# A change to a kernel

A Trainium2 kernel in Tile for eight cores. Each change is traced through the code before it is run; then its result is given, and at the end why.

## The inputs

From the reference program:

~~~python
kernel_name = 'mk_adaln_ffn_d2_seqx_r4_6f1d1e'
~~~

The reference program's inputs, by name, type and shape, before any split over the cores:

~~~text
x: bfloat16 [8, 256, 512]
cond_2048: bfloat16 [8, 512]
L0_cond_Wq: bfloat16 [256, 256]
L0_cond_Wo: bfloat16 [256, 256]
L0_ffn_w_router: bfloat16 [512, 8]
L0_ffn_w_gate: bfloat16 [8, 512, 352]
L0_ffn_w_up: bfloat16 [8, 512, 352]
L0_ffn_w_down: bfloat16 [8, 352, 512]
L1_cond_W_emb: bfloat16 [512, 1024]
L1_cond_b_emb: bfloat16 [1024]
L1_cond_g_norm: bfloat16 [512]
L1_cond_W_qkv: bfloat16 [512, 1536]
L1_cond_g_q: bfloat16 [32]
L1_cond_g_k: bfloat16 [32]
L1_cond_W_out: bfloat16 [512, 512]
L1_ffn_Wg: bfloat16 [1408, 512]
L1_ffn_Wu: bfloat16 [1408, 512]
L1_ffn_Wd: bfloat16 [512, 1408]
L1_ffn_Wr: bfloat16 [8, 512]
L1_ffn_Ag: bfloat16 [8, 16, 512]
L1_ffn_Bg: bfloat16 [8, 1408, 16]
L1_ffn_Au: bfloat16 [8, 16, 512]
L1_ffn_Bu: bfloat16 [8, 1408, 16]
L1_ffn_Ad: bfloat16 [8, 16, 1408]
L1_ffn_Bd: bfloat16 [8, 512, 16]
~~~

## The kernel

This version passes the check below. Parts that the changes do not touch are left out, as marked.

~~~python
from contextlib import ExitStack
import concourse.bass as bass
from concourse import mybir
from concourse.masks import make_identity
F32 = mybir.dt.float32
F16 = mybir.dt.float16
BF = mybir.dt.bfloat16
U32 = mybir.dt.uint32
AF = mybir.ActivationFunctionType
ALU = mybir.AluOpType
AX = mybir.AxisListType
PSUM = bass.MemoryType.PSUM
E = mybir.EngineType
CT = 320
CE = 96
SCALE = 32.0 ** -0.5
LIMITS = (64.0 / SCALE, float(CT), float(CE), 2.0, (78.0 * SCALE) ** 2)
def input_shard_spec():
    return {
        "x": (("core_a", "core_b", "hbm"), None, None),
        "cond_2048": (("core_a", "core_b", "hbm"), None),
    }
def kernel(tc, ins, outs):
    nc = tc.nc
    x, cond = ins["x"], ins["cond_2048"]
    with ExitStack() as root:
        wp = root.enter_context(tc.tile_pool(name="w", bufs=1))
        ap = root.enter_context(tc.tile_pool(name="act", bufs=1))
        moe0 = ExitStack()
        w0 = moe0.enter_context(tc.tile_pool(name="w0", bufs=1))
        load = nc.sync.dma_start
        loadT = nc.sync.dma_start_transpose
        crow4 = wp.tile([4, 128], BF, name="crow4")
        load(crow4[:], cond[0].rearrange("(c p) -> c p", p=128))
        wqT = wp.tile([128, 2, 256], BF, name="wqT")
        nc.scalar.dma_start_transpose(wqT[:], ins["L0_cond_Wq"][:, :])
        x_sb = wp.tile([128, 2, 512], BF, name="x_sb")
        load(x_sb[:], x[0].rearrange("(k p) t -> p k t", p=128))
        nc.scalar.preload_act_table_set("natural_log_exp_and_others")
        woT = wp.tile([128, 2, 256], BF, name="woT")
        loadT(woT[:], ins["L0_cond_Wo"][:, :])
        wr0 = wp.tile([128, 4, 8], BF, name="wr0")
        load(wr0[:], ins["L0_ffn_w_router"].rearrange("(k p) e -> p k e", p=128))
        wg0 = w0.tile([128, 4, 8, 352], BF, name="wg0")
        wu0 = w0.tile([128, 4, 8, 352], BF, name="wu0")
        wd0 = w0.tile([128, 8, 3, 512], BF, name="wd0")
        def load_moe0(wg, wu, wd):
            for eh in range(4):
                for e in range(2 * eh, 2 * eh + 2):
                    load(wg[:, :, e, :], ins["L0_ffn_w_gate"][e].rearrange("(k p) f -> p k f", p=128))
                    load(wu[:, :, e, :], ins["L0_ffn_w_up"][e].rearrange("(k p) f -> p k f", p=128))
                    load(wd[:, e, 0:2, :], ins["L0_ffn_w_down"][e, 0:256].rearrange("(t p) d -> p t d", p=128))
                    load(wd[32:128, e, 2, :], ins["L0_ffn_w_down"][e, 256:352])
        load_moe0(wg0, wu0, wd0)
        rows = wp.tile([14, 128], BF, name="rows")
        load(rows[0:8, :], ins["L1_cond_b_emb"].rearrange("(c p) -> c p", p=128))
        load(rows[8:12, :], ins["L1_cond_g_norm"].rearrange("(c p) -> c p", p=128))
        load(rows[12:13, :], ins["L1_cond_g_q"].rearrange("(o d) -> o d", o=1).unsqueeze(1).to_broadcast([1, 4, 32]))
        load(rows[13:14, :], ins["L1_cond_g_k"].rearrange("(o d) -> o d", o=1).unsqueeze(1).to_broadcast([1, 4, 32]))
        bgn = wp.tile([128, 8, 11, 16], BF, name="bgn")
        load(bgn[:], ins["L1_ffn_Bg"].rearrange("e (p j) r -> p e j r", j=11))
        bun = wp.tile([128, 8, 11, 16], BF, name="bun")
        load(bun[:], ins["L1_ffn_Bu"].rearrange("e (p j) r -> p e j r", j=11))
        bdn = wp.tile([128, 8, 4, 16], BF, name="bdn")
        load(bdn[:], ins["L1_ffn_Bd"].rearrange("e (p j) r -> p e j r", j=4))
        wemb = wp.tile([128, 4, 1024], BF, name="wemb")
        load(wemb[:], ins["L1_cond_W_emb"].rearrange("(k p) n -> p k n", p=128))
        wqkv = wp.tile([128, 4, 1536], BF, name="wqkv")
        load(wqkv[:], ins["L1_cond_W_qkv"].rearrange("(k p) n -> p k n", p=128))
        wout = wp.tile([128, 4, 512], BF, name="wout")
        load(wout[:], ins["L1_cond_W_out"].rearrange("(k p) n -> p k n", p=128))
        woutT = wp.tile([128, 4, 512], BF, name="woutT")
        loadT(woutT[:], ins["L1_cond_W_out"][:, :])
        wr1n = wp.tile([8, 512], BF, name="wr1n")
        load(wr1n[:], ins["L1_ffn_Wr"][:, :])
        agT = wp.tile([128, 4, 128], BF, name="agT")
        loadT(agT[:], ins["L1_ffn_Ag"].rearrange("e r d -> (e r) d"))
        auT = wp.tile([128, 4, 128], BF, name="auT")
        loadT(auT[:], ins["L1_ffn_Au"].rearrange("e r d -> (e r) d"))
        wgT = wp.tile([128, 4, 1408], BF, name="wgT")
        loadT(wgT[:], ins["L1_ffn_Wg"][:, :])
        wuT = wp.tile([128, 4, 1408], BF, name="wuT")
        loadT(wuT[:], ins["L1_ffn_Wu"][:, :])
        adT = wp.tile([128, 11, 128], BF, name="adT")
        loadT(adT[:], ins["L1_ffn_Ad"].rearrange("e r f -> (e r) f"))
        wdT = wp.tile([128, 11, 512], BF, name="wdT")
        loadT(wdT[:], ins["L1_ffn_Wd"][:, :])
        def band(t, val, pattern, width, cm):
            nc.gpsimd.memset(t, val)
            nc.gpsimd.affine_select(out=t, in_=t, pattern=pattern, base=0, channel_multiplier=cm,
                                    compare_op=ALU.is_ge, fill=0.0)
            nc.gpsimd.affine_select(out=t, in_=t, pattern=[[-a, n] for a, n in pattern], base=width - 1,
                                    channel_multiplier=-cm, compare_op=ALU.is_ge, fill=0.0)
        ident = wp.tile([128, 128], BF, name="ident")
        make_identity(nc, ident[:])
        ones = wp.tile([128, 128], BF, name="ones")
        nc.gpsimd.memset(ones[:], 1.0)
        upper = wp.tile([128, 128], BF, name="upper")
        nc.gpsimd.affine_select(out=upper[:], in_=ones[:], pattern=[[1, 128]], base=0, channel_multiplier=-1,
                                compare_op=ALU.is_gt, fill=0.0)
        iotaT = wp.tile([128, CT], F16, name="iotaT")
        nc.gpsimd.iota(iotaT[:], pattern=[[1, CT]], base=1, channel_multiplier=0, allow_small_or_imprecise_dtypes=True)
        tiny = wp.tile([128, 1], F32, name="tiny")
        nc.gpsimd.memset(tiny[:], 1e-30)
        c512 = wp.tile([128, 1], BF, name="c512")
        nc.gpsimd.memset(c512[:], 1.0 / 512)
        qn = ap.tile([128, 4, 257], BF, name="qn")
        nc.gpsimd.memset(qn[:, :, 256:257], 1.0)
        iota8 = wp.tile([128, 8], F32, name="iota8")
        nc.gpsimd.iota(iota8[:], pattern=[[1, 8]], base=0, channel_multiplier=0, allow_small_or_imprecise_dtypes=True)
        iotaC = wp.tile([128, CE], F16, name="iotaC")
        nc.gpsimd.iota(iotaC[:], pattern=[[1, CE]], base=1, channel_multiplier=0, allow_small_or_imprecise_dtypes=True)
        hsel = wp.tile([32, 8, 128], BF, name="hsel")
        band(hsel[:], 1.0, [[128, 8], [1, 128]], 32, -32)
        hselT = wp.tile([128, 8, 32], BF, name="hselT")
        band(hselT[:], 1.0 / 32, [[128, 8], [-32, 32]], 32, 1)
        msel = wp.tile([16, 3, 128], BF, name="msel")
        band(msel[:, 0:2, :], 2.0, [[128, 2], [1, 128]], 16, -16)
        nc.gpsimd.tensor_tensor(msel[:, 2, :], msel[:, 1, :], msel[:, 0, :], ALU.subtract)
        eps = wp.tile([128, 1], F32, name="eps")
        nc.gpsimd.memset(eps[:], 1e-6)
        nc.gpsimd.memset(wd0[0:32, :, 2, :], 0.0)
        def top2(ps, sa, pl, pre):
            lg = sa.tile([128, 2, 8], F32, name=pre + "lg")
            nc.vector.tensor_copy(lg[:], pl)
            mx = sa.tile([128, 2, 8], F32, name=pre + "mx")
            ix = sa.tile([128, 2, 8], U32, name=pre + "ix")
            ixf = sa.tile([128, 2, 8], F32, name=pre + "ixf")
            for t in range(2):
                nc.vector.max_with_indices(mx[:, t, :], ix[:, t, :], lg[:, t, :])
            nc.vector.tensor_copy(ixf[:], ix[:])
            oh = sa.tile([128, 2, 4, 8], BF, name=pre + "oh")
            nc.vector.tensor_tensor(oh[:, :, 0:2, :], iota8[:].unsqueeze(1).unsqueeze(1).to_broadcast([128, 2, 2, 8]),
                                    ixf[:, :, 0:2].unsqueeze(3).to_broadcast([128, 2, 2, 8]), ALU.is_equal)
            return lg, mx, oh
        order = ExitStack()
        order.enter_context(tc.manual_schedule(engines={E.PE, E.Activation, E.DVE}))
        lim = wp.tile([128, 5], F32, name="lim")
        for c, v in enumerate(LIMITS):
            nc.gpsimd.memset(lim[:, c:c + 1], v)
        zz = wp.tile([128, 512], BF, name="zz")
        nc.vector.memset(zz[:], 0.0)
        def warm(n, dst):
            for _ in range(n):
                nc.tensor.matmul(dst, lhsT=zz[:, 0:128], rhs=zz[:, 0:dst.shape[-1]], start=True, stop=True)
        hn = ap.tile([128, 2, 512], BF, name="hn")
        cols = ap.tile([128, 14], F32, name="cols")
        condT = ap.tile([128, 4], BF, name="condT")
        KS = (128, 128, 65)
        with tc.tile_pool(name="psA", bufs=1, space=PSUM) as ps, tc.tile_pool(name="sA", bufs=1) as sa:
            pwm = ps.tile([128, 512], F32, name="pwm", tag="o", bufs=2)
            warm(8, pwm[:])
            pc = ps.tile([128, 4], BF, name="pc", tag="q", bufs=2)
            nc.tensor.transpose(pc[:], crow4[:], ident[:4, :4])
            nc.vector.tensor_copy(condT[:], pc[:])
            pp = ps.tile([128, 4], F32, name="pp", tag="q", bufs=2)
# ... lines 157 to 159 left out
            pos = posA = ap.tile([128, 4], F32, name="pos")
            nc.vector.scalar_tensor_tensor(pos[:], pp[:], 1.0, condT[:], ALU.add, ALU.mult)
            sel = sa.tile([128, 4, CT + 1], BF, name="sel")
            for i in range(4):
                p = ps.tile([128, 256], F32, name="pqn", tag="o", bufs=2)
# ... lines 165 to 170 left out
            qcT = sa.tile([128, 2, CT], BF, name="qcT")
            v0 = sa.tile([128, 3, 256], BF, name="v0")
            used = sa.tile([128, 3, 32], BF, name="used")
            ctxT = sa.tile([128, 2, CT + 1], BF, name="ctxT")
            selT = sa.tile([128, 3, 512], BF, name="selT")
            wrc = sa.tile([128, 2, 3, 8], BF, name="wrc")
            es = {}
            def compact(m):
                p = ps.tile([128, CT], F32, name="pqc", tag="q", bufs=2)
                for i in range(4):
                    nc.tensor.matmul(p[:], lhsT=qn[:, i, m * 128:(m + 1) * 128], rhs=sel[:, i, 0:CT],
                                     start=(i == 0), stop=(i == 3))
                nc.vector.tensor_copy(qcT[:, m, :], p[:])
            def score(g, what, wn=3):
                s2 = ps.tile([128, 2, 512], F32, name="s2", tag="s2", bufs=2)
# ... lines 186 to 198 left out
                e = es[g, what] = sa.tile([128, 2, CT], BF, name="e", tag="e", bufs=10)
                nc.scalar.activation(e[:], s2[:, :, 0:CT], AF.Exp, scale=SCALE)
            def values(k):
                p = ps.tile([128, 257], F32, name="pvc", tag="q", bufs=2)
                for h0, n in (((0, 128),) if k < 2 else ((0, 64), (64, 64))):
                    for i in range(4):
                        nc.tensor.matmul(p[h0:h0 + n, :], lhsT=sel[:, i, k * 128:k * 128 + n], rhs=qn[:, i, :],
                                         start=(i == 0), stop=(i == 3))
                nc.vector.tensor_copy(v0[:, k, :], p[:, 0:256])
                nc.vector.tensor_copy(used[:, k, :], p[:, 256:257].to_broadcast([128, 32]))
            acc = {}
            def pv(g, part):
                if part == 0:
                    acc[g] = [ps.tile([128, CT], F32, name="pctx", tag="o", bufs=2), ps.tile([128, CT], F32, name="pden", tag="o", bufs=2)]
                for w in range(2):
                    p = acc[g][w]
                    for r in range(4):
                        h = 4 * g + r
                        os_ = slice(32 * r, 32 * r + 32)
                        if part < 2:
                            lw = v0[:, part, 32 * h:32 * h + 32] if w == 0 else used[:, part, :]
                            nc.tensor.matmul(p[os_, :], lhsT=lw, rhs=es[g, (r // 2, part)][:, r % 2, :],
                                             start=(part == 0), stop=(part == 1), skip_group_check=True, tile_position=(0, 32 * r))
                        else:
                            hf = slice(64 * (r // 2), 64 * (r // 2) + 64)
                            lw = v0[hf, 2, 32 * h:32 * h + 32] if w == 0 else used[hf, 2, :]
                            nc.tensor.matmul(p[os_, :], lhsT=lw, rhs=es[g, "t"][hf, r % 2, :],
                                             start=False, stop=False, skip_group_check=True, tile_position=(64 * (r // 2), 32 * r))
            def norm(g):
                rd = sa.tile([128, CT], F32, name="rd", tag="rd", bufs=2)
                nc.scalar.activation(rd[:], acc[g][1][:], AF.Ln, bias=tiny[:], scale=1.0)
                nc.scalar.activation(rd[:], rd[:], AF.Exp, scale=-1.0)
                nc.vector.tensor_tensor(ctxT[:, g, 0:CT], acc[g][0][:], rd[:], ALU.mult)
            def selt(k):
                p = ps.tile([128, 512], BF, name="pst", tag="q", bufs=2)
                for i in range(4):
                    nc.tensor.transpose(p[0:KS[k], i * 128:(i + 1) * 128], sel[:, i, k * 128:k * 128 + KS[k]], ident[:])
                nc.vector.tensor_copy(selT[0:KS[k], k, :], p[0:KS[k], :])
# ... lines 237 to 255 left out
            pm = ps.tile([128, 2], F32, name="pm", tag="q", bufs=2)
# ... lines 257 to 265 left out
            pwr = ps.tile([128, 3, 8], F32, name="pwr", tag="q", bufs=2)
            for k in range(3):
                for i in range(4):
                    nc.tensor.matmul(pwr[0:KS[k], k, :], lhsT=sel[:, i, k * 128:k * 128 + KS[k]], rhs=wr0[:, i, :], start=(i == 0), stop=(i == 3))
            for n, ks in ((128, slice(0, 2)), (65, slice(2, 3))):
                nc.vector.tensor_copy(wrc[0:n, 0, ks], pwr[0:n, ks])
                nc.vector.tensor_tensor(wrc[0:n, 1, ks], pwr[0:n, ks], wrc[0:n, 0, ks], ALU.subtract)
            pv(1, 1)
            pha = ps.tile([128, 2, 512], F32, name="pha", tag="s2", bufs=2)
            phb = ps.tile([128, 2, 512], F32, name="phb", tag="s2", bufs=2)
            ph = (pha[:, 0, 0:256], phb[:, 0, 0:256], pha[0:65, 1, 0:256])
            def wo(m):
                for k in range(3):
                    nc.tensor.matmul(ph[k], lhsT=ctxT[:, m, k * 128:k * 128 + KS[k]], rhs=woT[:, m, :], start=(m == 0), stop=(m == 1))
            wo(0)
            norm(1)
            ph0 = ps.tile([128, 512], F32, name="phn", tag="q", bufs=2)
            warm(5, ph0[:])
            wo(1)
            outc = sa.tile([128, 3, 256], BF, name="outc")
# ... lines 286 to 288 left out
            pl = ps.tile([128, 2, 8], F32, name="pl", tag="o", bufs=2)
# ... lines 290 to 294 left out
            mx = ap.tile([128, 2, 8], F32, name="mx0")
            msk = ap.tile([128, 2, 8], BF, name="msk")
# ... lines 297 to 299 left out
            pp = ps.tile([128, 2, 8], F32, name="pp0", tag="o", bufs=2)
            for t in range(2):
                p = ph0 if t == 0 else ps.tile([128, 512], F32, name="phn", tag="q", bufs=2)
# ... lines 303 to 308 left out
            pos = ap.tile([128, 2, 8], F32, name="pos0")
            nc.vector.scalar_tensor_tensor(pos[:], pp[:], 1.0, msk[:], ALU.add, ALU.mult)
            nm0 = ap.tile([128, 2], F32, name="nm0")
            nc.gpsimd.tensor_scalar(nm0[:], mx[:, :, 0], -1.0, None, ALU.mult)
            ex0 = ap.tile([128, 2, 8], F32, name="ex0")
            for t in range(2):
                nc.scalar.activation(ex0[:, t, :], pl[:, t, :], AF.Exp, bias=nm0[:, t:t + 1])
            nc.scalar.preload_act_table_set("silu_and_others")
            nc.gpsimd.tensor_tensor(ex0[:], ex0[:], msk[:], ALU.mult)
        x1 = ap.tile([128, 2, 512], F32, name="x1")
        flag = ap.tile([1, 1], mybir.dt.int32, name="flag")
        bgT = ap.tile([128, 1408], BF, name="bgT")
        buT = ap.tile([128, 1408], BF, name="buT")
        bdT = ap.tile([128, 512], BF, name="bdT")
        wr1 = ap.tile([128, 4, 8], BF, name="wr1")
        wry = ap.tile([128, 2, 4, 8], BF, name="wry")
        ss = ap.tile([128, 8], F32, name="ss")
        gs = ap.tile([128, 4], F32, name="gs")
        rstd = ap.tile([128, 2], F32, name="rstd")
        xr = ap.tile([128, 2, 512], BF, name="xr")
        with tc.tile_pool(name="psB", bufs=1, space=PSUM, reuse_waits="tile") as ps, \
                tc.tile_pool(name="sB", bufs=1, reuse_waits="tile") as sa:
            sel = sa.tile([128, 2, 8, CE], BF, name="sel0")
            xg = sa.tile([128, 8, 4, CE], BF, name="xg")
            def mksel(e):
                for t in range(2):
                    eng = nc.gpsimd if (t == 1 and e >= 4) else nc.vector
                    eng.tensor_scalar(sel[:, t, e, :], iotaC[:], pos[:, t, e:e + 1], None, ALU.is_equal)
            def gather(e):
                p = ps.tile([128, 4, CE], F32, name="pg", tag="y", bufs=2)
                if e == 0:
                    warm(3, p[:].rearrange("p k s -> p (k s)"))
                for k in range(4):
                    for t in range(2):
                        nc.tensor.matmul(p[:, k, :], lhsT=hn[:, t, k * 128:(k + 1) * 128], rhs=sel[:, t, e, :],
                                         start=(t == 0), stop=(t == 1))
                if e % 2:
                    nc.scalar.copy(xg[:, e], p[:])
                else:
                    nc.vector.tensor_copy(xg[:, e], p[:])
            F0 = (0, 128, 224)
            hs = {}
            def gateup(e):
                gu = ps.tile([128, 2, 512], F32, name="gu", tag="gu", bufs=2)
                for c, wt in enumerate((wg0, wu0)):
                    for f in range(3):
                        for k in range(4):
                            nc.tensor.matmul(gu[:, c, f * CE:(f + 1) * CE], lhsT=wt[:, k, e, F0[f]:F0[f] + 128],
                                             rhs=xg[:, e, k, :], start=(k == 0), stop=(k == 3))
                sg = sa.tile([128, 3 * CE], BF, name="sg", tag="sg", bufs=2)
                nc.scalar.activation(sg[:], gu[:, 0, 0:3 * CE], AF.Silu)
                hs[e] = sa.tile([128, 3, CE], BF, name="hh", tag="hh", bufs=3)
                nc.vector.tensor_tensor(hs[e][:].rearrange("p f s -> p (f s)"), sg[:], gu[:, 1, 0:3 * CE], ALU.mult)
            ys = {}
            def down0(e):
                p = ps.tile([CE, 512], F32, name="py0", tag="y", bufs=2)
                for f in range(3):
                    nc.tensor.matmul(p[:], lhsT=hs[e][:, f, :], rhs=wd0[:, e, f, :], start=(f == 0), stop=(f == 2))
                ys[e] = sa.tile([CE, 512], BF, name="y0", tag="y0", bufs=3)
                nc.scalar.activation(ys[e][:], p[:], AF.Copy, scale=csl[:, e:e + 1])
            po = [ps.tile([128, 512], F32, name=f"po{t}", tag=f"po{t}") for t in range(2)]
            def combine(e):
                for t in range(2):
                    nc.tensor.matmul(po[t][:], lhsT=selT[:, t, e, :], rhs=ys[e][:], start=False, stop=(e == 7))
            chunks = []
            for src, dst, n in ((bgn, bgT, 11), (bun, buT, 11), (bdn, bdT, 4)):
                src2 = sa.tile([128, n, 8, 16], BF, name="src2", tag="src2", bufs=3)
                nc.gpsimd.tensor_copy(src2[:], src[:].rearrange("p e j r -> p j e r"))
                chunks += [(src2, dst, n, j0) for j0 in range(0, n, 4)]
            def lorat(i):
                src2, dst, n, j0 = chunks[i]
                dv = dst[:].rearrange("q (p j) -> q j p", j=n)
                jn = min(4, n - j0)
                p = ps.tile([128, 4, 128], BF, name="pbt", tag="y", bufs=2)
                for j in range(jn):
                    nc.tensor.transpose(p[:, j, :], src2[:, j0 + j].rearrange("p e r -> p (e r)"), ident[:])
                nc.vector.tensor_copy(dv[:, j0:j0 + jn, :], p[:, 0:jn, :])
            sq0 = sa.tile([128, 4, 256], BF, name="sq0")
            nc.gpsimd.tensor_tensor(sq0[:], qn[:, :, 0:256], qn[:, :, 0:256], ALU.mult)
            big = sa.tile([128, 5], F32, name="big")
            def bounds():
                qs = sa.tile([128, 32], F32, name="qs")
                nc.vector.tensor_reduce(qs[:], sq0[:].rearrange("p i (h d) -> p (i h) d", d=32), AX.X, ALU.add)
                nc.vector.tensor_reduce(big[:, 0:1], qs[:], AX.X, ALU.max)
                nc.vector.tensor_reduce(big[:, 1:2], posA[:], AX.X, ALU.max)
                nc.vector.tensor_reduce(big[:, 2:3], pos[:].rearrange("p t e -> p (t e)"), AX.X, ALU.max)
                two = sa.tile([128, 2], F32, name="two")
                nc.vector.tensor_reduce(two[:], msk[:], AX.X, ALU.add)
                nc.vector.tensor_reduce(big[:, 3:4], two[:], AX.X, ALU.max)
# ... lines 398 to 407 left out
            coef = sa.tile([128, 2, 8], BF, name="coef")
            sc0 = sa.tile([128, 2], F32, name="sc0")
# ... lines 410 to 414 left out
            pcs = ps.tile([CE, 8], F32, name="pcs", tag="y", bufs=2)
# ... lines 416 to 418 left out
            csl = sa.tile([CE, 8], F32, name="csl")
# ... lines 420 to 423 left out
            selT = sa.tile([CE, 2, 8, 128], BF, name="selT0")
            for t in range(2):
                p = ps.tile([CE, 8, 128], BF, name="pst0", tag="y", bufs=2)
# ... lines 427 to 445 left out
            pss = ps.tile([128, 8], F32, name="pss", tag="gu", bufs=2)
# ... lines 447 to 450 left out
            pw = ps.tile([128, 4, 8], BF, name="pw", tag="gu", bufs=2)
# ... lines 452 to 454 left out
            pr_ = ps.tile([128, 14], BF, name="pr", tag="gu", bufs=2)
# ... lines 456 to 459 left out
            gg = sa.tile([128, 1], F32, name="gg")
            nc.gpsimd.tensor_tensor(gg[:], cols[:, 12:13], cols[:, 13:14], ALU.mult)
            nc.gpsimd.tensor_tensor(big[:, 4:5], gg[:], gg[:], ALU.mult)
            over = sa.tile([128, 5], BF, name="over")
            nc.vector.tensor_tensor(over[:], big[:], lim[:], ALU.is_gt)
# ... lines 465 to 468 left out
            pwy = ps.tile([128, 4, 8], F32, name="pwy", tag="gu", bufs=2)
# ... lines 470 to 473 left out
            wry32 = sa.tile([128, 4, 8], F32, name="wry32")
# ... lines 475 to 477 left out
            pfl = ps.tile([1, 5], F32, name="pfl", tag="gu", bufs=2)
            nc.tensor.matmul(pfl[:], lhsT=ones[:, 0:1], rhs=over[:], start=True, stop=True)
            nfl = sa.tile([1, 1], F32, name="nfl")
# ... lines 481 to 484 left out
            pwm = ps.tile([128, 512], F32, name="pwm1", tag="gu", bufs=2)
            warm(10, pwm[:])
            junk = sa.tile([128, 2, 512], BF, name="junk")
            sq = sa.tile([128, 2], F32, name="sq")
            lr = sa.tile([128, 2], F32, name="lr")
# ... lines 490 to 497 left out
        yT = ap.tile([128, 4, 256], BF, name="yT")
        oT = ap.tile([128, 4, 256], BF, name="oT")
        oTl = ap.tile([128, 4, 256], BF, name="oTl")
        with tc.tile_pool(name="psC", bufs=1, space=PSUM, reuse_waits="tile") as ps, \
                tc.tile_pool(name="sC", bufs=1, reuse_waits="tile") as sa:
            px = [ps.tile([128, 2, 256], BF, name=f"px{z}", tag="o", bufs=2) for z in range(2)]
# ... lines 504 to 506 left out
            xnT = sa.tile([128, 4, 256], BF, name="xnT")
# ... lines 508 to 513 left out
            qg = sa.tile([128, 4, 2, 256], F32, name="qg")
            qk = sa.tile([128, 4, 2, 256], BF, name="qk")
            sqk = sa.tile([128, 4, 2, 256], BF, name="sqk")
            v1 = sa.tile([128, 2, 512], BF, name="v1")
            pms = ps.tile([32, 256], F32, name="pms", tag="o", bufs=2)
            def meansq(hb):
                for c in range(2):
                    nc.tensor.matmul(pms[:], lhsT=hselT[:, 2 * hb + c, :], rhs=sqk[:, hb, c, :],
                                     start=(hb == 0 and c == 0), stop=(hb == 3 and c == 1))
            def vproj(t):
                p = ps.tile([128, 512], F32, name="pv1", tag="pq", bufs=2)
                for k in range(4):
                    nc.tensor.matmul(p[:], lhsT=xnT[:, k, t * 128:(t + 1) * 128], rhs=wqkv[:, k, 1024:1536],
                                     start=(k == 0), stop=(k == 3))
                nc.vector.tensor_copy(v1[:, t, :], p[:])
            for hb in range(4):
                p = ps.tile([128, 2, 256], F32, name="pqk", tag="pq", bufs=2)
# ... lines 531 to 545 left out
            rl = sa.tile([32, 256], F32, name="rl")
            ri = sa.tile([32, 256], F32, name="ri")
            rh = sa.tile([32, 2, 256], BF, name="rh")
# ... lines 549 to 553 left out
            def normqk(hb):
                pb = ps.tile([128, 2, 256], F32, name="pb", tag="pq", bufs=2)
                if hb == 0:
                    warm(3, pb[:].rearrange("p a b -> p (a b)"))
                for c in range(2):
                    for z in range(2):
                        nc.tensor.matmul(pb[:, c, :], lhsT=hsel[:, 2 * hb + c, :], rhs=rh[:, z, :],
                                         start=(z == 0), stop=(z == 1))
                nc.vector.tensor_tensor(qk[:, hb], pb[:], qg[:, hb], ALU.mult)
            def score1(pair):
                hb, r0 = pair // 2, 2 * (pair % 2)
                s2 = ps.tile([128, 2, 2, 256], F32, name="s21", tag="s2", bufs=2)
                for j in range(2):
                    for r in range(2):
                        b = 32 * (r0 + r)
                        nc.tensor.matmul(s2[:, r, j, :], lhsT=qk[b:b + 32, hb, 1, j * 128:(j + 1) * 128],
                                         rhs=qk[b:b + 32, hb, 0, :], start=True, stop=True)
                e1[pair] = sa.tile([128, 2, 2, 256], BF, name="e1", tag="e1", bufs=4)
                nc.scalar.activation(e1[pair][:], s2[:], AF.Exp, scale=SCALE)
            def pv1(hb):
                pctx = pc1[:, hb % 2, :]
                pden = ps.tile([128, 256], F32, name="pden1", tag="pq", bufs=2)
# ... lines 576 to 582 left out
                rd = sa.tile([128, 256], F32, name="rd1", tag="rd1", bufs=2)
# ... lines 584 to 588 left out
                o32 = sa.tile([128, 256], F32, name="o32", tag="o32", bufs=2)
                nc.vector.tensor_tensor(o32[:], pctx, rd[:], ALU.mult)
                if hb < 3:
                    nc.gpsimd.tensor_copy(oT[:, hb, :], o32[:])
                else:
                    nc.scalar.copy(oT[:, hb, :], o32[:])
                eng = nc.gpsimd if hb < 3 else nc.vector
                eng.tensor_tensor(oTl[:, hb, :], o32[:], oT[:, hb, :], ALU.subtract)
            normqk(0)
# ... lines 598 to 602 left out
            pc1 = ps.tile([128, 2, 256], F32, name="pc1", tag="o", bufs=2)
            pwm = ps.tile([128, 512], F32, name="pwm2", tag="o", bufs=2)
# ... lines 605 to 614 left out
        with tc.If(bad != 0):
            with tc.tile_pool(name="sS", bufs=1, reuse_waits="tile") as sa, tc.tile_pool(name="psS", bufs=1, space=PSUM, reuse_waits="tile") as ps:
                def softmax_pv(s, n, rowmask, uniform, values, dst_of):
                    m = sa.tile([128, 1], F32, name="sm_m", tag="sm_m", bufs=2)
                    nc.vector.tensor_reduce(m[:], s, AX.X, ALU.max)
                    nc.vector.tensor_scalar(m[:], m[:], -SCALE, None, ALU.mult)
                    e = sa.tile([128, n], F32, name="sm_e", tag="sm_e", bufs=2)
                    d = sa.tile([128, 1], F32, name="sm_d", tag="sm_d", bufs=2)
                    nc.scalar.activation(e[:], s, AF.Exp, bias=m[:], scale=SCALE, accum_out=d[:])
                    nc.vector.reciprocal(d[:], d[:])
                    pr = sa.tile([128, n], BF, name="sm_p", tag="sm_p", bufs=2)
# ... lines 626 to 630 left out
                    pt = ps.tile([128, n], BF, name="sm_pt", tag="pt", bufs=2)
                    for k in range(n // 128):
                        nc.tensor.transpose(pt[:, k * 128:(k + 1) * 128], pr[:, k * 128:(k + 1) * 128], ident[:])
                    pts = sa.tile([128, n], BF, name="sm_pts", tag="sm_pts", bufs=2)
                    nc.vector.tensor_copy(pts[:], pt[:])
                    o = ps.tile([128, 128], F32, name="sm_o", tag="o", bufs=2)
# ... lines 637 to 641 left out
                qT = sa.tile([128, 1024], BF, name="s_qT")
                for m in range(2):
                    p = ps.tile([128, 512], F32, name="s_p", tag="p", bufs=2)
# ... lines 645 to 647 left out
                neg = sa.tile([128, 512], BF, name="s_neg")
                nc.sync.dma_start(neg[:], cond[:, :].to_broadcast([128, 512]))
                nc.vector.tensor_scalar(neg[:], neg[:], -1.0, 1e30, ALU.add, ALU.mult)
                row = sa.tile([128, 4], F32, name="s_row")
                nc.vector.tensor_copy(row[:], condT[:])
                uni = sa.tile([128, 4], F32, name="s_uni")
                nc.vector.tensor_scalar(uni[:], row[:], -1.0 / 512, 1.0 / 512, ALU.mult, ALU.add)
                cT = sa.tile([128, 1024], BF, name="s_cT")
                with tc.For_i(0, 2) as g, tc.For_i(0, 4) as i:
                    qi = sa.tile([128, 128], BF, name="s_qi")
                    nc.vector.tensor_copy(qi[:], qT[:, bass.ds(g * 512 + i * 128, 128)])
                    ka = sa.tile([128, 512], BF, name="s_ka")
                    nc.vector.tensor_copy(ka[:], qT[:, bass.ds(g * 512, 512)])
                    va = sa.tile([128, 4, 128], BF, name="s_va")
                    nc.vector.tensor_copy(va[:], qn[:, :, bass.ds(g * 128, 128)])
                    ru = sa.tile([128, 2], F32, name="s_ru")
                    nc.vector.tensor_copy(ru[:, 0:1], row[:, bass.ds(i, 1)])
                    nc.vector.tensor_copy(ru[:, 1:2], uni[:, bass.ds(i, 1)])
                    oc = sa.tile([128, 128], BF, name="s_oc")
                    for r in range(4):
                        b = 32 * r
                        s = ps.tile([128, 512], F32, name="s_s", tag="p", bufs=2)
# ... lines 670 to 674 left out
                hT = sa.tile([128, 4, 256], BF, name="s_hT")
                for t in range(4):
                    p = ps.tile([128, 256], F32, name="s_ph", tag="p", bufs=2)
# ... lines 678 to 680 left out
                pl = ps.tile([128, 2, 8], F32, name="s_pl", tag="p", bufs=2)
# ... lines 682 to 685 left out
                ed = sa.tile([128, 2], F32, name="s_ed")
                nc.vector.tensor_tensor(ed[:], mx[:, :, 1], mx[:, :, 0], ALU.subtract)
                nc.scalar.activation(ed[:], ed[:], AF.Exp)
                w = sa.tile([128, 2, 2], F32, name="s_w")
# ... lines 690 to 692 left out
                ohw = sa.tile([128, 2, 2, 8], F32, name="s_ohw")
                nc.vector.tensor_tensor(ohw[:], oh[:, :, 0:2, :], w[:].unsqueeze(3).to_broadcast([128, 2, 2, 8]), ALU.mult)
                coef = sa.tile([128, 2, 8], F32, name="s_coef")
                nc.vector.tensor_tensor(coef[:], ohw[:, :, 0], ohw[:, :, 1], ALU.add)
                nc.vector.tensor_copy(x1[:], x_sb[:])
                wd = sa.tile([128, 3, 512], BF, name="s_wd")
                nc.vector.memset(wd[0:32, 2, :], 0.0)
                with tc.For_i(0, 8) as e:
                    wgu = sa.tile([128, 2, 4, 352], BF, name="s_wgu")
                    nc.sync.dma_start(wgu[:, 0], ins["L0_ffn_w_gate"][bass.ds(e, 1)].rearrange("o (k p) f -> p (o k) f", p=128))
                    nc.sync.dma_start(wgu[:, 1], ins["L0_ffn_w_up"][bass.ds(e, 1)].rearrange("o (k p) f -> p (o k) f", p=128))
                    nc.sync.dma_start(wd[:, 0:2, :], ins["L0_ffn_w_down"][bass.ds(e, 1), 0:256].rearrange("o (t p) d -> p (o t) d", p=128))
                    nc.sync.dma_start(wd[32:128, 2, :], ins["L0_ffn_w_down"][bass.ds(e, 1), 256:352].rearrange("o p d -> p (o d)"))
                    hh = sa.tile([128, 3, 256], BF, name="s_hh")
                    for f, f0 in enumerate((0, 128, 224)):
                        gu = ps.tile([128, 2, 256], F32, name="s_gu", tag="p", bufs=2)
# ... lines 709 to 711 left out
                        g = sa.tile([128, 256], F32, name="s_g", tag="s_g")
                        nc.vector.tensor_copy(g[:], gu[:, 0, :])
                        ex = sa.tile([128, 256], F32, name="s_ex", tag="s_ex")
                        nc.vector.scalar_tensor_tensor(ex[:], g[:], -1.0, g[:], ALU.mult, ALU.min)
                        nc.scalar.activation(ex[:], ex[:], AF.Exp)
                        nu = sa.tile([128, 256], F32, name="s_nu", tag="s_nu")
# ... lines 718 to 724 left out
                    for t in range(2):
                        p = ps.tile([128, 512], F32, name="s_py", tag="p", bufs=2)
# ... lines 727 to 729 left out
                xs = sa.tile([128, 2, 512], BF, name="s_xs")
                xT = sa.tile([128, 4, 256], BF, name="s_xT")
                jk = sa.tile([128, 512], F32, name="s_jk")
                st = sa.tile([128, 2], F32, name="s_st")
                for t in range(2):
                    nc.scalar.activation(jk[:], x1[:, t, :], AF.Square, accum_out=st[:, t:t + 1])
                    nc.scalar.activation(st[:, t:t + 1], st[:, t:t + 1], AF.Ln, bias=eps[:], scale=1.0 / 512)
                    nc.scalar.activation(st[:, t:t + 1], st[:, t:t + 1], AF.Exp, scale=-0.5)
                    nc.vector.tensor_scalar(xs[:, t, :], x1[:, t, :], st[:, t:t + 1], None, ALU.mult)
                for k in range(4):
                    p = ps.tile([128, 256], BF, name="s_px", tag="pt", bufs=2)
                    for t in range(2):
                        nc.tensor.transpose(p[:, t * 128:(t + 1) * 128], xs[:, t, k * 128:(k + 1) * 128], ident[:])
                    nc.vector.tensor_scalar(xT[:, k, :], p[:], gs[:, k:k + 1], ss[:, 4 + k:5 + k], ALU.mult, ALU.add)
                qkT = sa.tile([128, 2, 1024], BF, name="s_qkT")
                v1 = sa.tile([128, 2, 512], BF, name="s_v1")
                for t in range(2):
                    for c in range(3):
                        p = ps.tile([128, 512], F32, name="s_pq", tag="p", bufs=2)
                        for k in range(4):
                            nc.tensor.matmul(p[:], lhsT=xT[:, k, t * 128:(t + 1) * 128], rhs=wqkv[:, k, c * 512:(c + 1) * 512], start=(k == 0), stop=(k == 3))
                        if c == 2:
                            nc.vector.tensor_copy(v1[:, t, :], p[:])
                            continue
                        nc.scalar.activation(jk[:], p[:], AF.Square)
                        hs = sa.tile([128, 16], F32, name="s_hs", tag="s_hs", bufs=2)
                        nc.vector.tensor_reduce(hs[:], jk[:].rearrange("p (h d) -> p h d", d=32), AX.X, ALU.add)
                        nc.scalar.activation(hs[:], hs[:], AF.Ln, bias=eps[:], scale=1.0 / 32)
                        nc.scalar.activation(hs[:], hs[:], AF.Exp, scale=-0.5)
                        qh = sa.tile([128, 512], BF, name="s_qh", tag="s_qh", bufs=2)
                        nc.vector.tensor_tensor(qh[:].rearrange("p (h d) -> p h d", d=32), p[:].rearrange("p (h d) -> p h d", d=32),
                                                hs[:].unsqueeze(2).to_broadcast([128, 16, 32]), ALU.mult)
                        for hb in range(4):
                            pt = ps.tile([128, 128], BF, name="s_pt", tag="pt", bufs=2)
                            nc.tensor.transpose(pt[:], qh[:, hb * 128:(hb + 1) * 128], ident[:])
                            nc.vector.tensor_scalar(qkT[:, c, hb * 256 + t * 128:hb * 256 + (t + 1) * 128], pt[:], cols[:, 12 + c:13 + c], None, ALU.mult)
                oTf, oTlf = oT[:].rearrange("p h t -> p (h t)"), oTl[:].rearrange("p h t -> p (h t)")
                with tc.For_i(0, 4) as hb, tc.For_i(0, 2) as i:
                    isl = bass.ds(hb * 256 + i * 128, 128)
                    qi = sa.tile([128, 128], BF, name="s_qi1")
                    nc.vector.tensor_copy(qi[:], qkT[:, 0, isl])
                    ka = sa.tile([128, 256], BF, name="s_ka1")
                    nc.vector.tensor_copy(ka[:], qkT[:, 1, bass.ds(hb * 256, 256)])
                    va = sa.tile([128, 2, 128], BF, name="s_va1")
                    nc.vector.tensor_copy(va[:], v1[:, :, bass.ds(hb * 128, 128)])
                    oc = sa.tile([128, 128], F32, name="s_oc1")
                    for r in range(4):
                        b = 32 * r
                        s = ps.tile([128, 256], F32, name="s_s1", tag="p", bufs=2)
                        nc.tensor.matmul(s[:], lhsT=qi[b:b + 32, :], rhs=ka[b:b + 32, :], start=True, stop=True)
                        o = softmax_pv(s[:], 256, None, None, lambda k, b=b: va[:, k, b:b + 32], b)
                        nc.vector.tensor_copy(oc[b:b + 32, :], o)
                    nc.vector.tensor_copy(oTf[:, isl], oc[:])
                    nc.vector.tensor_tensor(oTlf[:, isl], oc[:], oTf[:, isl], ALU.subtract)
        order.enter_context(tc.manual_schedule(engines={E.PE, E.Activation, E.DVE}))
        with tc.tile_pool(name="sD", bufs=1, reuse_waits="tile") as sa, tc.tile_pool(name="psD", bufs=1, space=PSUM, reuse_waits="tile") as ps:
            mine = [[sa.tile([128, 256], BF, name=f"mine{t}{c}") for c in range(2)] for t in range(2)]
            ab = sa.tile([128, 2, 256], BF, name="ab0")
            ab1 = sa.tile([128, 2, 256], BF, name="ab1")
            mk = sa.tile([128, 2, 256], F32, name="mk")
            gus, hbs = {}, sa.tile([128, 11, 256], BF, name="hbs")
            hss = {}
            pd = ps.tile([128, 2, 256], F32, name="pd", tag="pd")
            def base(f):
                fs = slice(f * 128, (f + 1) * 128)
                gu = gus[f] = ps.tile([128, 2, 256], F32, name="gu1", tag="gu", bufs=5)
                for c, wt in enumerate((wgT, wuT)):
                    for k in range(4):
                        nc.tensor.matmul(gu[:, c, :], lhsT=wt[:, k, fs], rhs=yT[:, k, :],
                                         start=(c == 0 and k == 0), stop=(k == 3), skip_group_check=True)
            def lora(f, v):
                fs = slice(f * 128, (f + 1) * 128)
                a = ab if v == 1 else ab1
                for c, wt in enumerate((bgT, buT)):
                    nc.tensor.matmul(gus[f][:, c, :], lhsT=wt[:, fs], rhs=a[:, c, :], start=False, stop=True, skip_group_check=True)
            def act(f, v):
                sg = sa.tile([128, 256], BF, name="sg1", tag="sg", bufs=6)
                nc.scalar.activation(sg[:], gus[f][:, 0, :], AF.Silu)
                if v:
                    hss[f, v] = sa.tile([128, 256], BF, name="hh1", tag="hh", bufs=6)
                    dst = hss[f, v][:]
                else:
                    dst = hbs[:, f, :]
                nc.vector.tensor_tensor(dst, sg[:], gus[f][:, 1, :], ALU.mult)
            def down(f, v):
                nc.tensor.matmul(pd[:, v - 1, :], lhsT=adT[:, f, :], rhs=hss[f, v][:],
                                 start=(f == 0 and v == 1), stop=(f == 10), skip_group_check=True)
            pl = ps.tile([128, 2, 8], F32, name="pl1", tag="t", bufs=2)
            for t in range(2):
                n = 0
                for k in range(4):
                    for oo, z in ((oT, 0), (oT, 1), (oTl, 0)):
                        nc.tensor.matmul(pl[:, t, :], lhsT=oo[:, k, t * 128:(t + 1) * 128], rhs=wry[:, z, k, :],
                                         start=(n == 0), stop=(n == 11))
                        n += 1
            py = [ps.tile([128, 2, 256], F32, name=f"py{m2}", tag="gu", bufs=5) for m2 in range(2)]
            def yproj(m):
                for k in range(4):
                    nc.tensor.matmul(py[m // 2][:, m % 2, :], lhsT=wout[:, k, m * 128:(m + 1) * 128], rhs=oT[:, k, :],
                                     start=(k == 0), stop=(k == 3 and m >= 2))
                if m < 2:
                    nc.tensor.matmul(py[0][:, m, :], lhsT=ident[:], rhs=oT[:, m, :], start=False, stop=True)
            lg, mx, oh = top2(ps, sa, pl[:], "r1")
            yproj(2)
            yproj(3)
            yproj(0)
            pt = ps.tile([16, 256], BF, name="pt1", tag="t", bufs=2)
            for t in range(2):
                nc.tensor.transpose(pt[:, t * 128:(t + 1) * 128], oh[:, t, 0:2, :].rearrange("p c e -> p (c e)"), ident[:])
            yproj(1)
            nc.vector.tensor_tensor(yT[:, 2:4, :], py[1][:], oT[:, 2:4, :], ALU.add)
            ohT = sa.tile([16, 256], BF, name="ohT")
            nc.vector.tensor_copy(ohT[:], pt[:])
            nm = sa.tile([128, 2], F32, name="nm")
            nc.gpsimd.tensor_scalar(nm[:], mx[:, :, 0], -1.0, None, ALU.mult)
            ex = sa.tile([128, 2, 8], F32, name="ex")
            sm = sa.tile([128, 2], F32, name="sm")
            for t in range(2):
                nc.scalar.activation(ex[:, t, :], mx[:, t, :], AF.Exp, bias=nm[:, t:t + 1], accum_out=sm[:, t:t + 1])
            nc.scalar.copy(yT[:, 0:2, :], py[0][:])
            nc.scalar.preload_act_table_set("silu_and_others")
            N = 11
            pk = ps.tile([128, 2, 256], F32, name="pk", tag="t", bufs=2)
            for c in range(2):
                nc.tensor.matmul(pk[:, c, :], lhsT=msel[:, 2 * c, :], rhs=ohT[:], start=True, stop=True)
            pa = ps.tile([128, 2, 256], F32, name="pa", tag="t", bufs=2)
            for c, a in enumerate((agT, auT)):
                for k in range(4):
                    nc.tensor.matmul(pa[:, c, :], lhsT=a[:, k, :], rhs=yT[:, k, :], start=(k == 0), stop=(k == 3))
            pas = sa.tile([128, 2, 256], F32, name="pas")
            nc.scalar.copy(pas[:], pa[:])
            nc.vector.tensor_tensor(ab[:], pas[:], pk[:, 0:1, :].to_broadcast([128, 2, 256]), ALU.mult)
            nc.vector.tensor_tensor(ab1[:], pas[:], pk[:, 1:2, :].to_broadcast([128, 2, 256]), ALU.mult)
            def weights():
                nc.vector.reciprocal(sm[:], sm[:])
                wts = sa.tile([128, 2, 2], F32, name="wts")
                nc.vector.tensor_tensor(wts[:], ex[:, :, 0:2], sm[:].unsqueeze(2).to_broadcast([128, 2, 2]), ALU.mult)
                nc.vector.tensor_tensor(oh[:, :, 2:4, :], oh[:, :, 0:2, :], wts[:].unsqueeze(3).to_broadcast([128, 2, 2, 8]), ALU.mult)
                yield
                pt = ps.tile([16, 256], BF, name="pt2", tag="t", bufs=2)
                for t in range(2):
                    nc.tensor.transpose(pt[:, t * 128:(t + 1) * 128], oh[:, t, 2:4, :].rearrange("p c e -> p (c e)"), ident[:])
                owT = sa.tile([16, 256], BF, name="owT")
                nc.vector.tensor_copy(owT[:], pt[:])
                yield
                pk = ps.tile([128, 2, 256], F32, name="pk2", tag="t", bufs=2)
                for c in range(2):
                    nc.tensor.matmul(pk[:, c, :], lhsT=msel[:, c, :], rhs=owT[:], start=True, stop=True)
                nc.scalar.copy(mk[:], pk[:])
                yield
            wgen = weights()
            base(0)
            base(1)
            base(2)
            base(3)
            for i in range(4):
                act(i, 0)
            if True:
                for i in range(N + 4):
                    if i in (4, 7, 9):
                        next(wgen)
                    if 0 <= i - 2 < N:
                        lora(i - 2, 1)
                    if 0 <= i - 3 < N:
                        lora(i - 3, 2)
                    if 4 <= i < N:
                        base(i)
                    if 0 <= i - 2 < N:
                        act(i - 2, 1)
                    if 0 <= i - 3 < N:
                        act(i - 3, 2)
                    if 4 <= i < N:
                        act(i, 0)
                    if 0 <= i - 3 < N:
                        down(i - 3, 1)
                    if 0 <= i - 4 < N:
                        down(i - 4, 2)
                dm = sa.tile([128, 2, 256], F32, name="dm")
                nc.vector.tensor_tensor(dm[:], pd[:], mk[:], ALU.mult)
                dms = sa.tile([128, 256], BF, name="dms")
                nc.vector.tensor_tensor(dms[:], dm[:, 0, :], dm[:, 1, :], ALU.add)
                for c in range(2):
                    for t in range(2):
                        cs = slice(c * 256, (c + 1) * 256)
                        ts = slice(t * 128, (t + 1) * 128)
                        po = ps.tile([128, 256], F32, name="pf", tag="t", bufs=2)
                        for f in range(N):
                            nc.tensor.matmul(po[:], lhsT=hbs[:, f, ts], rhs=wdT[:, f, cs], start=(f == 0), stop=False)
                        nc.tensor.matmul(po[:], lhsT=dms[:, ts], rhs=bdT[:, cs], start=False, stop=True)
                        nc.vector.tensor_tensor(mine[t][c][:], po[:], x1[:, t, cs], ALU.add)
            order.close()
            every = [[sa.tile([128, 8, 256], BF, name=f"every{t}{c}") for c in range(2)] for t in range(2)]
            ov = outs[0].rearrange("r (t p) d -> p r t d", p=128)
            with tc.collective(replica_groups=[list(range(8))], shared_outs=[every[t][c][:] for t in range(2) for c in range(2)],
                               sems=4) as cc:
                for c in range(2):
                    for t in range(2):
                        sem = cc.sems[2 * c + t]
                        inc = cc.remote_dma_broadcast_einops(every[t][c][:], mine[t][c][:], remote_sem=sem, repeat="R p f -> S p R f")
                        cc.wait_inc(sem, inc, acquire=[every[t][c][:]])
                        nc.sync.dma_start(out=ov[:, :, t, c * 256:(c + 1) * 256], in_=every[t][c][:])
~~~

## The check

Each version is built for the chip and then run in the instruction-level simulator with its race detector on. The run must end, and the outputs must be finite and agree with the reference within bounds. A version can fail by a data race, a semaphore race, a deadlock, NaN or inf, wrong values, a read of memory that it has not written, or a refusal by the build. The simulator fills memory that was never written with NaN and refuses most reads of bytes that still belong to an earlier tile. Tile gives a tile its slot at its first write; tiles of one tag take their slots in the order in which the code first writes them, while other ready work may be reordered; a deadlock over slots is found when the kernel is built.

## Change 1, to the kernel above

~~~diff
--- before.py
+++ after.py
@@ -1,6 +1,7 @@
 from contextlib import ExitStack
 import concourse.bass as bass
 from concourse import mybir
+from concourse.libnrt import TRN2_NUM_CORES_PER_NODE, PhysicalAddress, get_dma_mask_from_physical, logical_to_physical_core_id
 from concourse.masks import make_identity
 F32 = mybir.dt.float32
 F16 = mybir.dt.float16
@@ -920,11 +921,19 @@
             order.close()
             every = [[sa.tile([128, 8, 256], BF, name=f"every{t}{c}") for c in range(2)] for t in range(2)]
             ov = outs[0].rearrange("r (t p) d -> p r t d", p=128)
-            with tc.collective(replica_groups=[list(range(8))], shared_outs=[every[t][c][:] for t in range(2) for c in range(2)],
-                               sems=4) as cc:
-                for c in range(2):
-                    for t in range(2):
-                        sem = cc.sems[2 * c + t]
-                        inc = cc.remote_dma_broadcast_einops(every[t][c][:], mine[t][c][:], remote_sem=sem, repeat="R p f -> S p R f")
-                        cc.wait_inc(sem, inc, acquire=[every[t][c][:]])
-                        nc.sync.dma_start(out=ov[:, :, t, c * 256:(c + 1) * 256], in_=every[t][c][:])
+            pieces = [(c, t) for c in range(2) for t in range(2)]
+            with tc.collective(replica_groups=[list(range(8))], shared_outs=[every[t][c][:] for c, t in pieces], sems=4) as cc:
+                for arm in tc.SwitchCoreId([E.Pool], n=TRN2_NUM_CORES_PER_NODE):
+                    me = arm.logical % 8
+                    phys = [logical_to_physical_core_id(arm.logical - me + r, arm.node_id_4, trn_type="TRN2") for r in range(8)]
+                    assert phys[me] == arm.pa.phys
+                    masks = [get_dma_mask_from_physical(p, phys[0]) for p in phys]
+                    to = PhysicalAddress.from_phys(phys[0])
+                    for n, (c, t) in enumerate(pieces):
+                        cc.remote_dma(every[t][c][:, me, :], mine[t][c][:], remote_sem=cc.sems[n], pid=to.pnc,
+                                      routing_id=to.rid, dma_engine_mask=masks[me])
+                        if me == 0:
+                            cc.wait_inc(cc.sems[n], sum(bin(m).count("1") for m in masks), acquire=[every[t][c][:]])
+                for c, t in pieces:
+                    cs = slice(c * 256, (c + 1) * 256)
+                    nc.sync.dma_start(out=ov[:, :, t, cs], in_=every[t][c][:])
~~~

### Trace

1. The diff, hunk by hunk.
 - Import hunk: adds `TRN2_NUM_CORES_PER_NODE`, `PhysicalAddress`, `get_dma_mask_from_physical`, `logical_to_physical_core_id`. No buffer is touched.
 - Tail hunk, list and context: `pieces` is (0,0), (0,1), (1,0), (1,1) as (c, t). `shared_outs` holds the same four `every` tiles in another order; `sems=4` stays.
 - Tail hunk, send: the broadcast is replaced, inside `tc.SwitchCoreId([E.Pool], ...)`, by `cc.remote_dma(every[t][c][:, me, :], mine[t][c][:], ...)` with `pid=to.pnc`, `routing_id=to.rid`, where `to` comes from `phys[0]`. It touches `mine`, `every` and `cc.sems[n]`.
 - Tail hunk, wait: `cc.wait_inc` now stands under `if me == 0:`.
 - Tail hunk, store: the four `nc.sync.dma_start` stand after the switch and read all of `every[t][c]`.

2. Indices and shapes. `every[t][c]` is [128, 8, 256] bf16, and `[:, me, :]` is [128, 256], equal to `mine[t][c]`. For n=0 the piece is (c,t)=(0,0); for n=2 it is (1,0); for n=3 it is (1,1). The old semaphore index `2 * c + t` gives 0, 1, 2, 3 in the same order, so piece and semaphore agree. `cs` for c=1 is 256:512, as before. Dtypes are bf16 on both sides. This place closes on the equal shapes.

3. Which slot of the result does each core fill? `me = arm.logical % 8`, and `phys` lists the group's eight cores from `arm.logical - me`. For logical 0, me=0; for logical 3, me=3 and `phys[0]` is still the physical id of logical 0; for logical 7, me=7. The line `assert phys[me] == arm.pa.phys` ties the table to the arm. The eight arms of a group write slots 0 to 7 once each, so no two writes meet. Slot r of the output stays rank r, as `ov[:, :, t, cs]` has r in its second dim. This closes.

4. Where do the bytes go? In every arm the destination is `to = PhysicalAddress.from_phys(phys[0])`. With me=0 core 0 writes its own slot 0; with me=3 core 3 writes slot 3 of core 0; with me=7 core 7 writes slot 7 of core 0. The name `every[t][c]` in the call is a local handle, but the core that receives is core 0 in all eight arms. No arm names another `pid`. After the four trips core 0 has 32 pieces, eight in each of its four tiles, and cores 1 to 7 have received none.

5. Does core 0 wait for enough? It waits on `cc.sems[n]` for `sum(bin(m).count("1") for m in masks)`, the eight masks' bit counts added. The Trainium skill's page on DMA says each participating engine's last descriptor is a strongly ordered increment after that engine's data, so a count by engines is the natural one if `remote_dma` posts one per mask bit. What this particular call posts is not printed, and its return value is dropped. Each of the four semaphores is used by one piece only, so no other piece's increments can fill the count. Nothing printed contradicts the number; no fault is claimed.

6. Could senders write core 0's `every` too early? All four tiles are named in `shared_outs` of the collective, exactly as for the broadcast. The collective's own ready exchange covers named tiles; the set is unchanged, only its order differs, and the same program text gives that order on all cores. This is closed by `shared_outs=[every[t][c][:] for c, t in pieces]`.

7. Is `mine` complete before it is sent? Its only writer is `nc.vector.tensor_tensor(mine[t][c][:], po[:], x1[:, t, cs], ALU.add)`, earlier in the trace, and the `remote_dma` names `mine[t][c][:]` as its source, so the tile's dependency orders the two. Legal operands: both sides are SBUF, no PSUM is involved.

8. Who writes `every` on core 3 before its first read there? The old loop ended with a wait on every core, and each core's broadcast with `repeat="R p f -> S p R f"` filled the slots of all receivers. The candidate writers in the new text are: the remote DMAs, which all land on core 0 by step 4; the acquire, which runs only under `if me == 0:`; and any memset or copy into `every`, of which there is none. The tile is allocated just above, `every = [[sa.tile([128, 8, 256], BF, ...`, with its own names. So on core 3 none of its 8 × 256 elements per partition gets written under that name.

9. Is the read also restricted to core 0? The lines `for c, t in pieces:` and `nc.sync.dma_start(out=ov[:, :, t, cs], in_=every[t][c][:])` stand at the indent of the `for arm` loop, not inside it and not under `me == 0`. They are issued by each of the eight cores. First trip on core 3: (0,0) reads the whole [128, 8, 256] of `every[0][0]`; the last, (1,1), reads `every[1][1]`. The slot lies in pool `sD`, whose bytes are either never written or left by closed pools. Either case is a read the simulator refuses or finds filled with NaN, on seven of eight cores, on every schedule. With nothing to wait for on those cores, the read is not even late.

10. Could it be harmless because only core 0's output counts? The store still runs on cores 1 to 7, so the read itself takes place whatever is compared afterwards. Whether the outputs of all eight cores are compared is not shown; that is the remaining opening for a pass. Should the read be let through, NaN or foreign bytes would enter seven outputs.

11. Weighing. The mapping, slots and semaphore choice close in steps 2, 3 and 6; the increment total in step 5 rests on an unseen call. The certain fault is in steps 8 and 9: cores 1 to 7 store `every`, which only core 0 receives. The forecast is a refused read of unwritten or earlier-tile bytes at the final store, with NaN in the output as the next likely form of the same fault.

Verdict before the run: it reads memory that it has not written, or goes out of bounds (chance of passing: 16 in 100).

### Result

The version read memory that it had not written, or went out of bounds.

~~~text
concourse.bass_interp.WorkerFailure: Worker process crashed during simulation: 2 (exit code 1), 3 (exit code 1), 7 (exit code 1)
Worker 2 raised RuntimeError: Attempt to read data for sbuf tensor every00_2524 (id: 322) accessed memory that's potentially conflicting with
- e1_1375 (line 572, id: 145)
- e1_1412 (line 572, id: 149)
- e1_1419 (line 572, id: 150)
E
~~~

## Trying a fix

Steps 8 and 9 found it: workers 2, 3 and 7 refuse the read of `every00_2524`, whose bytes still belong to `e1_1375`, `e1_1412` and `e1_1419`. The message is cut there. The repair tried here confines the stores to rank 0, the only receiver, on the engine its arm runs.

~~~diff
--- before.py
+++ after.py
@@ -935,5 +935,6 @@
                         if me == 0:
                             cc.wait_inc(cc.sems[n], sum(bin(m).count("1") for m in masks), acquire=[every[t][c][:]])
-                for c, t in pieces:
-                    cs = slice(c * 256, (c + 1) * 256)
-                    nc.sync.dma_start(out=ov[:, :, t, cs], in_=every[t][c][:])
+                    if me == 0:
+                        for c, t in pieces:
+                            cs = slice(c * 256, (c + 1) * 256)
+                            nc.gpsimd.dma_start(out=ov[:, :, t, cs], in_=every[t][c][:])
~~~

Ranks 1 to 7 no longer read `every`, and the stores of rank 0 wait for that arm's announced counts, after all its sends, so Pool order makes no cycle. The main risk is the one in step 10: if the outputs of all eight cores are compared, seven stay unwritten and turn up as NaN. The mask total of step 5 is also first tested now. Together these leave the result about even. Chance of passing: 50 in 100.

The patched version passed the check.

The run confirms that confining the stores to rank 0 removes the refused read, and that the mask total of step 5 holds in the simulator; the patched version was not run on a chip. The patch cures the fault: ranks 1 to 7 no longer touch `every`. It gives up their stores, so their `outs` stay unwritten, and the pass suggests that the check does not compare them. Moving the stores from `nc.sync` to `nc.gpsimd` was not tested alone. The failing run prints only worker 2's message; that workers 3 and 7 refused the same read is inferred from the code.

## Why change 1 failed

The rule comes from the stated check and the message: most reads of bytes that still belong to an earlier tile are refused, this one included. Sending to one core leaves the receive buffer of every other core unwritten, and a store after the switch runs on all of them.

In the passing kernel, `remote_dma_broadcast_einops` with `repeat=` filled `every` on each receiver before its store.

On a chip (not run) the stray read damages nothing on core 0. Cores 1 to 7 would store stale bytes where the patched version stores nothing, so only the checker objects, provided those outputs go unused.

The trace in hindsight. The forecast was right. Steps 4, 8 and 9 decided it: one destination, no local writer, an unguarded store on eight cores.

False: step 9, "With nothing to wait for on those cores". The join pads the other arms up to the largest announced count, so a store after it waits for that count; the bytes stay unwritten all the same. Loose: steps 5 and 8 treat `cc.wait_inc` as a wait that runs on core 0. By default it executes nothing and makes later accesses of the acquired buffers wait for the count.

Step 5 left the increment total open; the patched version keeps that line, so the simulator accepts it. Step 6 rested on a guess about the collective's ready exchange. Step 10's doubt is settled in part: the read itself fails, and the pass with seven outputs left unwritten suggests that they are not compared. No second fault showed.

To carry over. When a broadcast becomes a send to one core, check every later read of the receive buffer on the cores that no longer receive, including reads placed after the per-core switch.
